# A change to a kernel

A Trainium2 kernel in raw Bass. Each change is traced through the code before it is run; then its result is given, and at the end why.

## The inputs

From the reference program:

~~~python
kernel_name = 'mk_decoder_postln_d4_seqx_r8_efa6a5'
~~~

The reference program's inputs, by name, type and shape:

~~~text
x: float32 [8, 256, 128]
ctx_1024: float32 [8, 64, 128]
mask_BxS2_ik0: int32 [8, 64]
mask_BxS2_bf1: bool [8, 64]
L0_attn_Wq: float32 [128, 128]
L0_attn_Wk: float32 [128, 128]
L0_attn_Wv: float32 [128, 128]
L0_attn_W_G: float32 [128, 128]
L0_attn_W_O: float32 [128, 128]
L0_xattn_Wq: float32 [128, 128]
L0_xattn_bq: float32 [128]
L0_xattn_Wk: float32 [128, 128]
L0_xattn_bk: float32 [128]
L0_xattn_Wv: float32 [128, 128]
L0_xattn_bv: float32 [128]
L0_xattn_Wo: float32 [128, 128]
L0_xattn_bo: float32 [128]
L0_ffn_Wr: float32 [128, 8]
L0_ffn_br: float32 [8]
L0_ffn_W1: float32 [8, 128, 512]
L0_ffn_b1: float32 [8, 512]
L0_ffn_W2: float32 [8, 512, 128]
L0_ffn_b2: float32 [8, 128]
L1_attn_Wq: float32 [128, 128]
L1_attn_bq: float32 [128]
L1_attn_Wk: float32 [128, 128]
L1_attn_bk: float32 [128]
L1_attn_Wv: float32 [128, 128]
L1_attn_bv: float32 [128]
L1_attn_W1: float32 [128, 128]
L1_attn_b1: float32 [128]
L1_attn_W2: float32 [512, 128]
L1_attn_b2: float32 [512]
L1_attn_W3: float32 [128, 512]
L1_attn_b3: float32 [128]
L1_xattn_key_matrix: float32 [128, 128]
L1_xattn_value_matrix: float32 [128, 128]
L1_ffn_Wr: float32 [128, 8]
L1_ffn_br: float32 [8]
L1_ffn_W1: float32 [8, 128, 256]
L1_ffn_b1: float32 [8, 256]
L1_ffn_W2: float32 [8, 256, 128]
L1_ffn_b2: float32 [8, 128]
L2_attn_Wq: float32 [128, 128]
L2_attn_Wk: float32 [128, 128]
L2_attn_Wv: float32 [128, 128]
L2_xattn_Wq: float32 [128, 128]
L2_xattn_bq: float32 [128]
L2_xattn_Wk: float32 [128, 128]
L2_xattn_bk: float32 [128]
L2_xattn_Wv: float32 [128, 128]
L2_xattn_bv: float32 [128]
L2_xattn_Wo: float32 [128, 128]
L2_xattn_bo: float32 [128]
L2_ffn_base_w: float32 [128, 128]
L2_ffn_base_b: float32 [128]
L2_ffn_gate_w: float32 [10, 128]
L2_ffn_lora_A: float32 [8, 16, 128]
L2_ffn_lora_B: float32 [8, 128, 16]
L3_attn_w_qkv: float32 [128, 3072]
L3_attn_w_out: float32 [1024, 128]
L3_attn_b_out: float32 [128]
L3_attn_ln_gamma: float32 [128]
L3_attn_ln_beta: float32 [128]
L3_xattn_Wq: float32 [128, 128]
L3_xattn_bq: float32 [128]
L3_xattn_Wk: float32 [128, 128]
L3_xattn_bk: float32 [128]
L3_xattn_Wv: float32 [128, 128]
L3_xattn_bv: float32 [128]
L3_xattn_Wo: float32 [128, 128]
L3_xattn_bo: float32 [128]
L3_ffn_weight: float32 [128, 128]
L3_ffn_gamma: float32 [128]
L3_ffn_beta: float32 [128]
~~~

## The kernel

This version passes the check below. Parts that the changes do not touch are left out, as marked.

~~~python
import numpy as np
import concourse.bass as bass
from concourse import mybir
from contextlib import ExitStack
ALU = mybir.AluOpType
ACT = mybir.ActivationFunctionType
AX = mybir.AxisListType
F32 = mybir.dt.float32
BF16 = mybir.dt.bfloat16
I32 = mybir.dt.int32
U32 = mybir.dt.uint32
U8 = mybir.dt.uint8
B, S, D, SK = 8, 256, 128, 64
P = 128
BATCHES_PER_STEP = 4
NB = BATCHES_PER_STEP
STEPS = B // NB
NC = NB // 2
# ... lines 19 to 25 stand in the diff
     ("L0_xattn_Wq", 128), ("L0_xattn_Wk", 128), ("L0_xattn_Wv", 128), ("L0_xattn_Wo", 128), ("L0_ffn_Wr", 8)],
    [("L0_ffn_W1", 8 * 512)],
# ... lines 28 to 60 left out
R_AT, R_TOTAL = spots(ROWS)
GAMMA = [1.0 - 2.0 ** (-5.0 - h) for h in range(8)]
def bf16_parts(value):
    parts = []
    for _ in range(3):
        part = (np.array(value, np.float32).view(np.uint32) & np.uint32(0xFFFF0000)).view(np.float32)
        parts.append(float(part))
        value = value - float(part)
    assert value == 0
    return parts
class Psum:
    def __init__(self, banks, full, read):
        self.banks, self.full, self.read_ = banks, full, read
        self.reset()
    def reset(self):
        self.next, self.place, self.uses, self.last, self.open = 0, {}, [0] * 8, [None] * 8, set()
    def take(self, pe, name, n=1):
# ... lines 78 to 90 left out
    def view(self, name):
        k, n, _ = self.place[name]
        return self.banks[:, k] if n == 1 else self.banks[:, k:k + n]
    def filled(self, name):
        self.open.discard(name)
        return self.full[self.place[name][0]]
    def made(self, name):
        k, _, count = self.place[name]
        return self.full[k], count
    def copied(self, name):
        k, _, count = self.place[name]
        return self.read_[k], count
class Own:
    def __init__(self, eng, step_sem, psum, sig):
        self.eng, self.step_sem, self.psum, self.sig = eng, step_sem, psum, sig
        self.count, self.last = {}, (step_sem, 0)
    def _next(self, sem, name):
        self.count[name] = self.count.get(name, 0) + 1
        self.last = (sem, self.count[name])
        return sem
    def step(self):
        return self._next(self.step_sem, "step")
    def flag(self, name):
        return self._next(self.sig(name), name)
    def read(self, product):
        self.last = self.psum.copied(product)
        return self.last[0]
    def own(self):
        return self.last
def decoder(nc, x, ctx_t, ctx_d, keep0, keep3, weights, bcols, rows, b2s, out):
    ctx = ExitStack()
    with ctx:
        sb = lambda n, s, d=F32: ctx.enter_context(nc.sbuf_tensor(n, s, d))
        sem = lambda n: ctx.enter_context(nc.semaphore(n))
# ... lines 125 to 127 left out
        setup_step, heads_made = sem("setup_step"), sem("heads_made")
        bank_full = [sem(f"bank_full{k}") for k in range(8)]
        bank_read = [sem(f"bank_read{k}") for k in range(8)]
        pe_step, dve_step, act_step, pool_step = (sem(n) for n in ("pe_step", "dve_step", "act_step", "pool_step"))
        loaded = sem("loaded")
        signals = {}
        def sig(name):
            if name not in signals:
                signals[name] = sem(name)
            return signals[name]
        psum = Psum(ctx.enter_context(nc.psum_tensor("banks", [P, 8, CH], F32)), bank_full, bank_read)
        WS = sb("WS", [P, W_TOTAL])
        W = lambda n: WS[:, W_AT[n][0]:W_AT[n][0] + W_AT[n][1]]
        BC = sb("BC", [P, B_TOTAL])
        bcol = lambda n, j=0: BC[:, B_AT[n][0] + j:B_AT[n][0] + j + 1]
        RW = sb("RW", [P, R_TOTAL])
        row = lambda n: RW[:, R_AT[n][0]:R_AT[n][0] + R_AT[n][1]]
        B2 = sb("B2", [8, 2, D])
        ident = sb("ident", [P, P])
        ident16 = sb("ident16", [P, P], BF16)
        ones16 = sb("ones16", [P, P], BF16)
        ones32 = sb("ones32", [P, 32])
        decay = sb("decay", [P, 8, S])
# ... lines 151 to 157 stand in the diff
        XALL = sb("XALL", [P, B * S // P, D])
        ABSMAX = sb("ABSMAX", [P, B * S // P])
        X = sb("X", [P, NT, D])
        R = sb("R", [P, NT, D])
        XB = sb("XB", [P, NT, D])
        XT = sb("XT", [P, T])
        CT = sb("CT", [P, NB, SK])
# ... lines 165 to 170 stand in the diff
        rstd = sb("rstd", [P, 16])
        ARENA = (nc.sbuf_bytes_remaining - 64) // 4
        arena = sb("arena", [P, ARENA])
        class Carve:
            def __init__(self, top):
                self.top, self.at = top, ARENA if top else 0
# ... lines 177 to 191 left out
        def bc(ap, axis, n):
            a = ap.unsqueeze(axis)
            shape = list(a.shape)
# ... lines 195 to 200 stand in the diff
            @block.sync
            def _(sp):
                sp.dma_start(RW[:], rows.partition_broadcast(P)).then_inc(small_loaded, 16)
                sp.dma_start(BC[:], bcols).then_inc(small_loaded, 16)
                sp.dma_start(B2[:], b2s.rearrange("l e d -> e l d")).then_inc(small_loaded, 16)
                sp.dma_start(XALL[:], x).then_inc(x_loaded, 16)
                for g in range(len(W_COLS)):
                    a, b = GROUP_AT[g], GROUP_AT[g + 1]
                    sp.dma_start(WS[:, a:b], weights[:, a:b]).then_inc(w_loaded[g], 16)
            @block.gpsimd
            def _(pool):
                pool.memset(ident[:], 0.0).then_inc(setup_step, 1)
# ... lines 213 to 218 stand in the diff
                pool.iota(expert[:], [[1, 8]], base=0, channel_multiplier=0,
                          allow_small_or_imprecise_dtypes=True).then_inc(setup_step, 1)
# ... lines 221 to 227 stand in the diff
                                   base=0, channel_multiplier=1).then_inc(setup_step, 1)
                pool.wait_ge(setup_step, 19)
                pool.affine_select(head_of8[:], head_of8[:], pattern=[[-8, 16]], compare_op=ALU.is_ge, fill=0.0,
                                   base=0, channel_multiplier=1).then_inc(setup_step, 1)
                pool.wait_ge(setup_step, 20)
# ... lines 233 to 249 stand in the diff
                for h in range(8):
                    nc.scalar.activation(decay[:, h, :], decay[:, h, :], ACT.Exp,
                                         scale=float(np.log(GAMMA[h]))).then_inc(consts_made, 1)
            @block.vector
            def _(dve):
# ... lines 255 to 260 stand in the diff
            dve.eng.wait_ge(*dve.own())
# ... lines 262 to 281 left out
        def end_sum_dve(dve, L, c, product=None, base=None):
# ... lines 283 to 292 left out
        def end_dve(dve, L, product=None, base=None):
# ... lines 294 to 300 left out
        def end_pe(pe, L, c):
            pe.wait_ge(sig(L + ".x"), c + 1)
            v = psum.take(pe, f"{L}.xT{c}")
            for t in range(4):
                ins = PE.transpose(v[:, tile(t)], X[:, 4 * c + t, :], ident[:])
            ins.then_inc(psum.filled(f"{L}.xT{c}"), 1)
        def end_act(act, L, c):
            act.eng.wait_ge(*psum.made(f"{L}.xT{c}"))
            A.copy(XT[:, chunk(c)], psum.view(f"{L}.xT{c}")).then_inc(act.read(f"{L}.xT{c}"), 1)
        def add_bias_pool(pool, L, before, bias, chunks=range(NC)):
# ... lines 311 to 315 left out
        def project_out_pe(pe, name, src_t, w, c):
            pe.wait_ge(*psum.copied(f"{name}T{c}"))
            v = psum.take(pe, f"{name}.out{c}")
            for t in range(4):
                ins = PE.matmul(v[:, tile(t)], src_t[:, tile(4 * c + t)], w, start=True, stop=True)
            ins.then_inc(psum.filled(f"{name}.out{c}"), 1)
        def turn_pe(pe, name, src, c):
            v = psum.take(pe, f"{name}T{c}")
            for t in range(4):
                ins = PE.transpose(v[:, tile(t)], src[:, 4 * c + t, :], ident[:])
            ins.then_inc(psum.filled(f"{name}T{c}"), 1)
        def move_act(act, product, dst):
            act.eng.wait_ge(*psum.made(product))
            v = psum.view(product)
            A.copy(dst, v).then_inc(act.read(product), 1)
# ... lines 331 to 493 left out
        def retention_pool(pool):
            def head_rstd(b):
                pool.eng.wait_ge(sig("ret.hvar"), b + 1)
                part = slice(16 * (b % 2), 16 * (b % 2) + 16)
# ... lines 498 to 503 left out
            for k in range(PAIRS):
                b, hp = divmod(k, 4)
# ... lines 506 to 511 left out
                G.tensor_tensor(ret.KM[:, k % 4], bc(ret.KT[:, b * S:b * S + S], 1, 2),
                                bc(head_of16[:, 2 * hp:2 * hp + 2], 2, S), ALU.mult).then_inc(pool.flag("ret.km"), 1)
            for b in range(NB):
# ... lines 515 to 544 stand in the diff
                pe.wait_ge(w_loaded[self.group], 16)
                v = psum.take(pe, f"{L}.k")
                PE.matmul(v[:, 0:NB * SK], self.w("Wk"), CT[:].rearrange("p b k -> p (b k)"),
                          start=True, stop=True).then_inc(psum.filled(f"{L}.k"), 1)
                self.values_pe(pe, 0)
            def queries_pe(self, pe, c):
                x_t_ready(pe, self.before, c)
# ... lines 552 to 632 stand in the diff
                pe.wait_ge(*psum.copied(f"{L}.pv{b}"))
                v = psum.take(pe, f"{L}.pn{b}")
                for t in range(2):
                    for half in range(2):
                        ins = PE.transpose(v[:, tile(2 * t + half)], self.PV[:, half, tile(t)], ident[:])
                ins.then_inc(psum.filled(f"{L}.pn{b}"), 1)
            def turn_out_pe(self, pe, c):
# ... lines 640 to 711 stand in the diff
                L = self.L
                self.out_dve(dve, NB - 2)
# ... lines 714 to 723 left out
            def start_dve(self, dve):
                L = self.L
                dve.eng.wait_ge(*dve.own())
# ... lines 727 to 734 stand in the diff
                kt = self.KT.rearrange("p b k -> p (b k)")
                if self.keep is not None:
# ... lines 737 to 749 left out
            def queries_dve(self, dve, c):
                L = self.L
# ... lines 752 to 767 stand in the diff
                if b >= 2:
                    dve.eng.wait_ge(*psum.made(f"{L}.pv{b - 2}"))
                v = psum.view(f"{L}.v{b}")[:, 0:D].rearrange("p (a j w) -> p a j w", j=2, w=8)
                bias = row(self.p + "_bv").rearrange("p (a j w) -> p a j w", j=2, w=8)
# ... lines 772 to 776 left out
            def out_dve(self, dve, b):
                L = self.L
                dve.eng.wait_ge(*psum.made(f"{L}.pn{b}"))
                v = psum.view(f"{L}.pn{b}").rearrange("p (a x) -> p a x", x=32)
                rc = self.rc[:, b % 2].rearrange("p a (b j) -> p (a b) j", j=2)
                dve.eng.wait_ge(*dve.own())
                V.reciprocal(rc, v[:, :, 16:18]).then_inc(dve.step(), 1)
                dve.eng.wait_ge(*dve.own())
                o = self.O[:, 2 * b:2 * b + 2].rearrange("p t (a j w) -> p (t a) j w", j=2, w=8)
                V.tensor_tensor(o, v[:, :, 0:16].rearrange("p a (j w) -> p a j w", j=2), bc(rc, 3, 8),
                                ALU.mult).then_inc(dve.read(f"{L}.pn{b}"), 1)
# ... lines 788 to 801 left out
            def spread_pool(self, pool, b):
# ... lines 803 to 811 stand in the diff
            pass
        class Moe:
            def __init__(self, L, prefix, before, top, group1, group2, J, b2, top2, skip=0):
# ... lines 815 to 925 left out
            def exp_act(self, act, c):
                act.eng.wait_ge(sig(self.L + ".shifted"), c + 1)
                A.activation(self.EL[:, ctiles(c)], self.EL[:, ctiles(c)], ACT.Exp).then_inc(act.flag(self.L + ".exp"), 1)
# ... lines 929 to 1053 left out
        def cosine_pe(pe, c, between=nothing):
# ... lines 1055 to 1110 left out
        def turn_probs_pe(pe, name, src, local, b, ready, count):
            pe.wait_ge(sig(ready), count)
            v = psum.take(pe, f"{name}.pT{b}")
            for kt in range(2):
                for t in range(2):
                    ins = PE.transpose(v[:, kt * S + t * P:kt * S + t * P + P], src[:, 2 * local + t, tile(kt)], ident[:])
            ins.then_inc(psum.filled(f"{name}.pT{b}"), 1)
        def cosine_act(act, c, between=nothing):
# ... lines 1119 to 1158 left out
        def cosine_dve(dve, c, between=nothing):
# ... lines 1160 to 1226 left out
        def one_pe(pe, c, between=nothing):
# ... lines 1228 to 1256 left out
        def one_act(act, c, between=nothing):
# ... lines 1258 to 1271 left out
        def one_dve(dve, c, between=nothing):
# ... lines 1273 to 1622 left out
        GROUPS = NB * 8
        class big:
# ... lines 1625 to 1628 left out
            mx = a(4, 2)
            HL = a(2, 2 * P, dt=BF16)
# ... lines 1631 to 1637 stand in the diff
            pe.wait_ge(w_loaded[6], 16)
            wq = W("L3_attn_w_qkv")
# ... lines 1640 to 1683 left out
            def values(n):
# ... lines 1685 to 1687 left out
                for kt in range(2):
                    for h in range(4):
                        PE.matmul(v[32 * h:32 * h + 32, 0:S], big.VV[:, n % 4, kt, 32 * h:32 * h + 32],
                                  big.E[:, n % 2, h, kt, :], start=kt == 0, stop=kt == 1)
                for h in range(4):
# ... lines 1693 to 1698 stand in the diff
            project(2)
            shifts(0)
            for n in range(GROUPS + 1):
                if n + 1 < GROUPS:
                    maxima(n + 1)
                if n < GROUPS:
# ... lines 1705 to 1727 stand in the diff
                    act.eng.wait_ge(*psum.made(f"big.e{n - 4}.1"))
# ... lines 1729 to 1732 left out
                A.copy(big.QK16[:, n % 2], v).then_inc(act.flag("big.qk16"), 1)
                A.copy(big.QK[:, n % 4], v).then_inc(act.read(f"big.qk{n}"), 1)
# ... lines 1735 to 1762 left out
        def big_dve(dve):
            def maxima(n):
                mx = big.mx.rearrange("p h t -> p t h")
                dve.eng.wait_ge(*dve.own())
                for pair in range(2):
                    dve.eng.wait_ge(*psum.made(f"big.m{n}.{pair}"))
                    v = psum.view(f"big.m{n}.{pair}").rearrange("p h (t k) -> p h t k", t=2)
                    V.tensor_reduce(big.mx[:, 2 * pair:2 * pair + 2], v, AX.X, ALU.max,
                                    negate=True).then_inc(dve.read(f"big.m{n}.{pair}"), 1)
# ... lines 1772 to 1776 left out
                V.tensor_tensor(shift_parts[:, n % 2, :, :, 1], mx, shift_parts[:, n % 2, :, :, 0],
                                ALU.subtract).then_inc(dve.flag("big.shift"), 1)
            def divide(n):
                b, g = divmod(n, 8)
                dve.eng.wait_ge(*dve.own())
                dve.eng.wait_ge(*psum.made(f"big.o{n}"))
# ... lines 1783 to 1789 stand in the diff
                    maxima(n + 1)
                if n in (19, 21, 23):
                    big_norm_dve(dve, 0, (n - 19) // 2)
                if n >= 1:
                    divide(n - 1)
                if n >= 9 and n % 8 == 1:
                    big_bias_dve(dve, n // 8 - 1)
        def big_bias_dve(dve, b):
            dve.eng.wait_ge(*psum.made(f"big.out{b}"))
            v = psum.view(f"big.out{b}")[:, 0:2 * P].rearrange("p (t d) -> p t d", t=2)
            V.tensor_tensor(R[:, 2 * b:2 * b + 2], v, bc(row("L3_attn_b_out"), 1, 2),
                            ALU.add).then_inc(dve.read(f"big.out{b}"), 1)
        def big_norm_dve(dve, c, part):
# ... lines 1803 to 1805 left out
            if part == 1:
                norm_apply(dve, c, r, y, "bign")
                dve.eng.wait_ge(*dve.own())
                V.tensor_tensor(y, y, bc(row("L3_attn_ln_gamma"), 1, 4), ALU.mult).then_inc(dve.step(), 1)
                dve.eng.wait_ge(*dve.own())
                V.tensor_tensor(y, y, bc(row("L3_attn_ln_beta"), 1, 4), ALU.add).then_inc(dve.step(), 1)
                dve.eng.wait_ge(*dve.own())
                V.tensor_tensor(r, y, X[:, ctiles(c)], ALU.add).then_inc(dve.step(), 1)
                end_sum_dve(dve, "big", c)
            if part == 2:
                end_norm_dve(dve, "big", c)
        def big_last_sum_dve(dve):
            big_bias_dve(dve, NB - 1)
            big_norm_dve(dve, 1, 0)
        def big_last_norm_dve(dve):
            big_norm_dve(dve, 1, 1)
            big_norm_dve(dve, 1, 2)
# ... lines 1823 to 1847 left out
        NCH = B // 2
# ... lines 1849 to 1861 left out
        def last_ffn():
# ... lines 1863 to 1865 left out
            with nc.Block(no_gpsimd_drain=True) as block:
# ... lines 1867 to 1957 left out
                def _(sp):
                    for c in range(NCH):
                        sp.wait_ge(sig("last.out"), c + 1)
                        sp.dma_start(out[:, ctiles(c), :], last.OUT[:, c]).then_inc(x_stored, 16)
                    sp.wait_ge(x_stored, 16 * NCH)
        def clear_counts():
            counts = sorted(s.num for s in bank_full + bank_read + [pe_step, dve_step, act_step, pool_step, loaded]
                            + list(signals.values()))
# ... lines 1966 to 1975 stand in the diff
                def _(sp):
                    sp.dma_start(CT[:], ctx_t[:, bass.ds(step * NB, NB), :]).then_inc(loaded, 16)
# ... lines 1978 to 1983 stand in the diff
                    x0.pe(eng, retention_last_out_pe)
# ... lines 1985 to 2074 left out
~~~

## The check

Each version is built for the chip and then run in the instruction-level simulator with its race detector on. The run must end, and the outputs must be finite and agree with the reference within bounds. A version can fail by a data race, a semaphore race, a deadlock, NaN or inf, wrong values, a read of memory that it has not written, or a refusal by the build. The simulator fills memory that was never written with NaN and refuses most reads of bytes that still belong to an earlier tile.

## Change 1, to the kernel above

~~~diff
--- before.py
+++ after.py
@@ -19,7 +19,7 @@
 T = NB * S
 NT = T // P
 CH = 512
-LOADS = 4
+LOADS = 8
 EPS = 1e-5
 W_COLS = [
     [("L0_attn_Wq", 128), ("L0_attn_Wk", 128), ("L0_attn_Wv", 128), ("L0_attn_W_G", 128), ("L0_attn_W_O", 128),
@@ -151,7 +151,12 @@
         head_of8 = sb("head_of8", [P, 16])
         head_of16 = sb("head_of16", [P, 8])
         shift_parts = sb("shift_parts", [P, 2, 2, 4, 32], BF16)
-        fills = sb("fills", [3, 2])
+        head_shifts = sb("head_shifts", [P, 2, 2, 4, 32], BF16)
+        fills = sb("fills", [P, 2])
+        fill_rows = sb("fill_rows", [P, 3])
+        head_in_group = sb("head_in_group", [P, 4])
+        shift_rows = sb("shift_rows", [P, 4])
+        pick_heads = sb("pick_heads", [P, 2, 2, SK], BF16)
         expert = sb("expert", [P, 8])
         minus_half = sb("minus_half", [P, 32])
         zeros = sb("zeros", [P, S])
@@ -165,6 +170,8 @@
         CD = sb("CD", [P, NB, 2 * SK])
         KEEP0 = sb("KEEP0", [P, NB, SK], I32)
         KEEP3 = sb("KEEP3", [P, NB, SK], U8)
+        KEEPC0 = sb("KEEPC0", [P, NB], I32)
+        KEEPC3 = sb("KEEPC3", [P, NB], U8)
         st = sb("st", [P, 16, 6])
         mv = sb("mv", [P, 16, 2])
         var = sb("var", [P, 16])
@@ -195,6 +202,7 @@
             shape[axis] = n
             return a.broadcast_to(shape)
         tile = lambda t: slice(t * P, (t + 1) * P)
+        row_group = lambda j: slice(32 * j, 32 * j + 32)
         chunk = lambda c: slice(c * CH, (c + 1) * CH)
         ctiles = lambda c: slice(4 * c, 4 * c + 4)
         with nc.Block(no_gpsimd_drain=True) as block:
@@ -213,6 +221,7 @@
                 pool.memset(head_of8[:], 1.0).then_inc(setup_step, 1)
                 pool.memset(head_of16[:], 0.0).then_inc(setup_step, 1)
                 pool.memset(shift_parts[:], 0.0).then_inc(setup_step, 1)
+                pool.memset(head_shifts[:], 0.0).then_inc(setup_step, 1)
                 pool.memset(ones32[:], 1.0).then_inc(setup_step, 1)
                 pool.memset(minus_half[:], -0.5).then_inc(setup_step, 1)
                 pool.memset(zeros[:], 0.0).then_inc(setup_step, 1)
@@ -221,7 +230,6 @@
                 for h in range(8):
                     pool.iota(decay[:, h, :], [[1, S]], base=0, channel_multiplier=-1,
                               allow_small_or_imprecise_dtypes=True).then_inc(setup_step, 1)
-                pool.memset(fills[:], 0.0).then_inc(setup_step, 1)
                 pool.memset(ones16[:], 1.0).then_inc(setup_step, 1)
                 pool.wait_ge(setup_step, 18)
                 pool.affine_select(ident[:], ident[:], pattern=[[-1, P]], compare_op=ALU.not_equal, fill=1.0,
@@ -233,17 +241,11 @@
                 pool.affine_select(head_of8[:], head_of8[:], pattern=[[8, 16]], compare_op=ALU.is_ge, fill=0.0,
                                    base=7, channel_multiplier=-1).then_inc(setup_step, 1)
                 pool.tensor_copy(ident16[:], ident[:]).then_inc(setup_step, 1)
-                for col, value in enumerate((1e9, 1e8)):
-                    for j, part in enumerate(bf16_parts(value)):
-                        pool.wait_ge(setup_step, 22 + 3 * col + j)
-                        pool.affine_select(fills[:, col:col + 1], fills[:, col:col + 1], pattern=[[0, 1]],
-                                           compare_op=ALU.not_equal, fill=part, base=-j,
-                                           channel_multiplier=1).then_inc(setup_step, 1)
                 pool.wait_ge(consts_made, 8)
                 for h in range(8):
                     pool.affine_select(decay[:, h, :], decay[:, h, :], pattern=[[1, S]], compare_op=ALU.is_ge,
                                        fill=0.0, base=0, channel_multiplier=-1).then_inc(setup_step, 1)
-                pool.wait_ge(setup_step, 36)
+                pool.wait_ge(setup_step, 30)
             @block.scalar
             def _(act):
                 act.wait_ge(setup_step, 17)
@@ -255,6 +257,25 @@
                 dve.wait_ge(setup_step, 22)
                 nc.vector.tensor_reduce(head_of16[:], head_of8[:].rearrange("p (h b) -> p h b", b=2), AX.X,
                                         ALU.add).then_inc(heads_made, 1)
+                nc.vector.tensor_reduce(head_in_group[:], head_of8[:].rearrange("p (j i) -> p i j", i=4), AX.X,
+                                        ALU.add).then_inc(heads_made, 1)
+                eye = ident[:].rearrange("p (j n i) -> p j n i", j=4, i=4)
+                nc.vector.tensor_reduce(shift_rows[:], eye[:, :, 0:3].rearrange("p j n i -> p i j n"), AX.XY,
+                                        ALU.add).then_inc(heads_made, 1)
+                nc.vector.tensor_reduce(fill_rows[:], eye[:, :, 0, 0:3].rearrange("p j i -> p i j"), AX.X,
+                                        ALU.add).then_inc(heads_made, 1)
+                dve.wait_ge(heads_made, 4)
+                nc.vector.tensor_copy(pick_heads[:].rearrange("p a h k -> p (a h) k"),
+                                      bc(shift_rows[:], 2, SK)).then_inc(heads_made, 1)
+                for col, value in enumerate((1e9, 1e8)):
+                    fill, (high, middle, low) = fills[:, col:col + 1], bf16_parts(value)
+                    nc.vector.tensor_scalar(fill, fill_rows[:, 0:1], high, None, ALU.mult).then_inc(heads_made, 1)
+                    dve.wait_ge(heads_made, 6 + 3 * col)
+                    nc.vector.scalar_tensor_tensor(fill, fill_rows[:, 1:2], middle, fill, ALU.mult,
+                                                   ALU.add).then_inc(heads_made, 1)
+                    dve.wait_ge(heads_made, 7 + 3 * col)
+                    nc.vector.scalar_tensor_tensor(fill, fill_rows[:, 2:3], low, fill, ALU.mult,
+                                                   ALU.add).then_inc(heads_made, 1)
                 dve.wait_ge(small_loaded, 48)
         V, A, G, PE = nc.vector, nc.scalar, nc.gpsimd, nc.tensor
         def norm_stats(dve, c, src, name, eps):
@@ -515,30 +536,94 @@
                 head_rstd(b)
             norm_rstd(pool, 0, "ret")
         class Cross:
-            def __init__(self, L, prefix, before, top, group, keep, fill, ends_in_next=False, last=False):
+            def __init__(self, L, prefix, before, top, group, keep, keepc, fill, ends_in_next=False, last=False):
                 self.L, self.p, self.before, self.group = L, prefix, before, group
-                self.keep, self.fill = keep, fill
+                self.keep, self.keepc, self.fill = keep, keepc, fill
                 self.ends_in_next, self.last = ends_in_next, last
+                self.parts = 2 if keep is None else 3
                 a = Carve(top)
                 self.QT = a(T)
                 self.KT = a(NB, SK)
-                self.KM = a(2, 16, SK)
+                self.KM = a(NB, 4, SK)
                 self.VB = a(2, 8, 32)
-                self.SS = a(3, 16, SK)
-                self.ET = a(2, 8, 2, P)
+                self.E = a(2, 8, S)
+                self.HL = a(2, S, dt=BF16)
                 self.PV = a(2, S)
                 self.O = R
                 self.OT = self.QT
-                self.mx = a(2, 16)
+                self.mx, self.rest = a(4, 2, 4), a(4, 2, 4)
                 self.rc = a(2, 2, 16)
                 self.keepf = a(NB, SK)
+                self.keepcf, self.fillc = a(NB), a(NB)
                 self.fillr = a(NB, SK, dt=BF16)
             def w(self, n):
                 return W(f"{self.p}_{n}")
             def pe(self, pe, out_before=None):
+                L = self.L
                 self.start_pe(pe)
                 self.queries_pe(pe, 0)
-                self.rounds_pe(pe, 0, NT, out_before)
+                self.maxima_pe(pe, 0)
+                if out_before:
+                    out_before(pe)
+                self.maxima_pe(pe, 1)
+                self.shifts_pe(pe, 0)
+                self.values_pe(pe, 1)
+                self.scores_pe(pe, 0)
+                end_pe(pe, self.before, 1)
+                self.queries_pe(pe, 1)
+                self.maxima_pe(pe, 2)
+                self.shifts_pe(pe, 1)
+                self.probs_pe(pe, 0)
+                self.scores_pe(pe, 1)
+                self.values_pe(pe, 2)
+                self.maxima_pe(pe, 3)
+                self.shifts_pe(pe, 2)
+                self.turn_probs_pe(pe, 0)
+                self.probs_pe(pe, 1)
+                self.scores_pe(pe, 2)
+                self.values_pe(pe, 3)
+                self.shifts_pe(pe, 3)
+                self.turn_probs_pe(pe, 1)
+                self.probs_pe(pe, 2)
+                self.scores_pe(pe, 3)
+                self.turn_out_pe(pe, 0)
+                self.turn_probs_pe(pe, 2)
+                project_out_pe(pe, f"{L}.o", self.OT, self.w("Wo"), 0)
+                self.probs_pe(pe, 3)
+                self.turn_probs_pe(pe, 3)
+                self.turn_out_pe(pe, 1)
+                if not self.last:
+                    end_pe(pe, L, 0)
+                project_out_pe(pe, f"{L}.o", self.OT, self.w("Wo"), 1)
+                if not self.ends_in_next and not self.last:
+                    end_pe(pe, L, 1)
+            def chunk_pe(self, pe, c):
+                L = self.L
+                self.queries_pe(pe, c)
+                b = 2 * c
+                self.maxima_pe(pe, b)
+                if c == 0:
+                    self.values_pe(pe, 1)
+                self.maxima_pe(pe, b + 1)
+                self.shifts_pe(pe, b)
+                self.scores_pe(pe, b)
+                self.shifts_pe(pe, b + 1)
+                self.probs_pe(pe, b)
+                self.scores_pe(pe, b + 1)
+                self.turn_probs_pe(pe, b)
+                self.probs_pe(pe, b + 1)
+                if c == 0:
+                    self.values_pe(pe, 2)
+                    self.turn_probs_pe(pe, b + 1)
+                    self.values_pe(pe, 3)
+                else:
+                    self.turn_out_pe(pe, 0)
+                    self.turn_probs_pe(pe, b + 1)
+                    project_out_pe(pe, f"{L}.o", self.OT, self.w("Wo"), 0)
+                    self.turn_out_pe(pe, 1)
+                    end_pe(pe, L, 0)
+                    project_out_pe(pe, f"{L}.o", self.OT, self.w("Wo"), 1)
+                    end_pe(pe, L, 1)
             def start_pe(self, pe):
                 L = self.L
                 pe.wait_ge(loaded, LOADS * 16)
@@ -552,81 +637,66 @@
                 v = psum.take(pe, f"{self.L}.q{c}")
                 PE.matmul(v, self.w("Wq"), XT[:, chunk(c)], start=True, stop=True)\
                     .then_inc(psum.filled(f"{self.L}.q{c}"), 1)
-            def chunk_pe(self, pe, c):
-                self.queries_pe(pe, c)
-                self.rounds_pe(pe, 4 * c, 4 * c + 4)
-            def rounds_pe(self, pe, first, last, out_before=None):
-                L = self.L
-                self.scores_pe(pe, first)
-                self.scores_pe(pe, first + 1)
-                if out_before:
-                    out_before(pe)
-                for t in range(first, last + 2):
-                    if t == 0:
-                        self.values_pe(pe, 1)
-                    if t + 2 < last:
-                        self.scores_pe(pe, t + 2)
-                    if t < last:
-                        self.turn_pe(pe, t)
-                    if t % 2 == 0 and t > first:
-                        self.probs_pe(pe, t // 2 - 1)
-                    if t % 2 == 1 and t > first + 1:
-                        self.turn_probs_pe(pe, (t - 3) // 2)
-                    if t % 2 == 1 and 3 <= t < 2 * NB - 1 and first == 0:
-                        self.values_pe(pe, (t + 1) // 2)
-                    if t == 1 and last == NT:
-                        end_pe(pe, self.before, 1)
-                        self.queries_pe(pe, 1)
-                    if t == NT - 1:
-                        self.turn_out_pe(pe, 0)
-                    if t == NT:
-                        project_out_pe(pe, f"{L}.o", self.OT, self.w("Wo"), 0)
-                if last == NT:
-                    self.turn_out_pe(pe, 1)
-                    if not self.last:
-                        end_pe(pe, L, 0)
-                    project_out_pe(pe, f"{L}.o", self.OT, self.w("Wo"), 1)
-                    if not self.ends_in_next and not self.last:
-                        end_pe(pe, L, 1)
             def values_pe(self, pe, b):
                 v = psum.take(pe, f"{self.L}.v{b}")
                 PE.matmul(v[:, 0:D], CD[:, b, :], self.w("Wv"), start=True, stop=True)\
                     .then_inc(psum.filled(f"{self.L}.v{b}"), 1)
-            def scores_pe(self, pe, t):
-                L, b = self.L, t // 2
-                if t % 4 == 0:
-                    pe.wait_ge(*psum.copied(f"{L}.q{t // 4}"))
-                if t % 2 == 0:
-                    pe.wait_ge(sig(L + ".km"), b + 1)
-                    if self.keep is not None and t == 0:
-                        pe.wait_ge(sig(L + ".fill"), 1)
-                v = psum.take(pe, f"{L}.s{t}", 2)
-                for half in range(2):
-                    km = self.KM[:, b % 2, 8 * half:8 * half + 8, :].rearrange("p h k -> p (h k)")
-                    ins = PE.matmul(v[:, half], self.QT[:, tile(t)], km, start=True, stop=self.keep is None)
-                    if self.keep is not None:
-                        ins = PE.matmul(v[:, half].rearrange("p (h k) -> p h k", h=8), ones16[0:3, :],
-                                        bc(self.fillr[0:3, b, :], 1, 8), start=False, stop=True)
-                ins.then_inc(psum.filled(f"{L}.s{t}"), 1)
-            def turn_pe(self, pe, t):
-                L = self.L
-                pe.wait_ge(sig(L + ".exp"), t + 1)
-                v = psum.take(pe, f"{L}.eT{t}", 2)
-                e = self.SS[:, t % 3].rearrange("p (a h) k -> p a (h k)", a=8)
-                for pair in range(8):
-                    ins = PE.transpose(v[:, pair // 4, tile(pair % 4)], e[:, pair, :], ident[:])
-                ins.then_inc(psum.filled(f"{L}.eT{t}"), 1)
+            def maxima_pe(self, pe, b):
+                L = self.L
+                if b % 2 == 0:
+                    pe.wait_ge(*psum.copied(f"{L}.q{b // 2}"))
+                pe.wait_ge(sig(L + ".km"), b + 1)
+                if self.keep is not None and b == 0:
+                    pe.wait_ge(sig(L + ".fill"), 1)
+                for pair in range(2):
+                    v = psum.take(pe, f"{L}.m{b}.{pair}", 2)
+                    for t in range(2):
+                        if self.keep is not None:
+                            for j in range(2):
+                                of = row_group(2 * pair + j)
+                                PE.matmul(v[:, j, t * S:t * S + S].rearrange("p (n k) -> p n k", k=SK), ones16[of, :],
+                                          bc(self.fillr[of, b, :], 1, 4), start=True, stop=False)
+                        for j in range(2):
+                            of = row_group(2 * pair + j)
+                            ins = PE.matmul(v[:, j, t * S:t * S + S], self.QT[of, tile(2 * b + t)],
+                                            self.KM[of, b].rearrange("p h k -> p (h k)"),
+                                            start=self.keep is None, stop=True)
+                    ins.then_inc(psum.filled(f"{L}.m{b}.{pair}"), 1)
+            def shifts_pe(self, pe, b):
+                L = self.L
+                pe.wait_ge(sig(L + ".shift"), b + 1)
+                v = psum.take(pe, f"{L}.hT{b}")
+                for t in range(2):
+                    ins = PE.transpose(v.bitcast(BF16)[:, tile(t)],
+                                       head_shifts[:, b % 2, t].rearrange("p j w -> p (j w)"), ident16[:])
+                ins.then_inc(psum.filled(f"{L}.hT{b}"), 1)
+            def scores_pe(self, pe, b):
+                L = self.L
+                pe.wait_ge(*psum.copied(f"{L}.hT{b}"))
+                for pair in range(2):
+                    v = psum.take(pe, f"{L}.s{b}.{pair}", 2)
+                    for hp in range(2):
+                        for j in range(2):
+                            of = row_group(2 * pair + j)
+                            PE.matmul(v[:, j, hp * S:hp * S + S], pick_heads[of, hp].rearrange("p h k -> p (h k)"),
+                                      self.HL[of, b % 2], start=True, stop=False)
+                        for j in range(2):
+                            of = row_group(2 * pair + j)
+                            ins = PE.matmul(v[:, j, hp * S:hp * S + S],
+                                            self.KM[of, b, 2 * hp:2 * hp + 2].rearrange("p h k -> p (h k)"),
+                                            self.QT[of, b * S:b * S + S], start=False, stop=True)
+                    ins.then_inc(psum.filled(f"{L}.s{b}.{pair}"), 1)
             def probs_pe(self, pe, b):
                 L = self.L
                 pe.wait_ge(*psum.copied(f"{L}.v{b}"))
-                pe.wait_ge(*psum.copied(f"{L}.eT{2 * b}"))
-                pe.wait_ge(*psum.copied(f"{L}.eT{2 * b + 1}"))
+                pe.wait_ge(*psum.copied(f"{L}.s{b}.0"))
+                pe.wait_ge(*psum.copied(f"{L}.s{b}.1"))
                 v = psum.take(pe, f"{L}.pv{b}")
                 for half in range(2):
                     for j in range(4):
                         pair = 4 * half + j
                         ins = PE.matmul(v[32 * j:32 * j + 32, half * S:half * S + S], self.VB[:, b % 2, pair, :],
-                                        self.ET[:, b % 2, pair].rearrange("p t q -> p (t q)"), start=True, stop=True)
+                                        self.E[:, b % 2, pair], start=True, stop=True)
                 ins.then_inc(psum.filled(f"{L}.pv{b}"), 1)
             def turn_probs_pe(self, pe, b):
                 L = self.L
@@ -640,72 +710,96 @@
                 pe.wait_ge(*psum.copied(f"{self.L}.pn{2 * c + 1}"))
                 turn_pe(pe, f"{self.L}.o", self.O, c)
             def act(self, act):
-                self.rounds_act(act, 0, NT)
+                L = self.L
+                self.shift_act(act, 0)
+                self.exp_act(act, 0)
+                end_act(act, self.before, 1)
+                self.shift_act(act, 1)
+                self.copy_act(act, 0)
+                self.exp_act(act, 1)
+                self.shift_act(act, 2)
+                self.copy_act(act, 1)
+                self.exp_act(act, 2)
+                self.shift_act(act, 3)
+                self.copy_act(act, 2)
+                self.exp_act(act, 3)
+                move_act(act, f"{L}.oT0", self.OT[:, chunk(0)])
+                self.copy_act(act, 3)
+                move_act(act, f"{L}.oT1", self.OT[:, chunk(1)])
+                if not self.last:
+                    end_act(act, L, 0)
+                if not self.ends_in_next and not self.last:
+                    end_act(act, L, 1)
             def chunk_act(self, act, c):
-                self.rounds_act(act, 4 * c, 4 * c + 4)
-            def rounds_act(self, act, first, last):
-                L = self.L
-                self.exp_act(act, first)
-                for t in range(first, last):
-                    if t + 1 < last:
-                        self.exp_act(act, t + 1)
-                    act.eng.wait_ge(*psum.made(f"{L}.eT{t}"))
-                    v = psum.view(f"{L}.eT{t}").rearrange("p a (j q) -> p (a j) q", j=4)
-                    if t >= 4:
-                        act.eng.wait_ge(*psum.made(f"{L}.pv{t // 2 - 2}"))
-                    A.copy(self.ET[:, (t // 2) % 2, :, t % 2], v).then_inc(act.read(f"{L}.eT{t}"), 1)
-                    if t == 1 and last == NT:
-                        end_act(act, self.before, 1)
-                    if t % 2 == 0 and t > first:
-                        self.copy_act(act, t // 2 - 1)
-                if last == NT:
+                L, b = self.L, 2 * c
+                self.shift_act(act, b)
+                self.exp_act(act, b)
+                self.shift_act(act, b + 1)
+                self.copy_act(act, b)
+                self.exp_act(act, b + 1)
+                if c == 0:
+                    self.copy_act(act, b + 1)
+                else:
+                    self.copy_act(act, b + 1)
                     move_act(act, f"{L}.oT0", self.OT[:, chunk(0)])
-                self.copy_act(act, last // 2 - 1)
-                if last == NT:
                     move_act(act, f"{L}.oT1", self.OT[:, chunk(1)])
-                    if not self.last:
-                        end_act(act, L, 0)
-                    if not self.ends_in_next and not self.last:
-                        end_act(act, L, 1)
+                    end_act(act, L, 0)
+                    end_act(act, L, 1)
+            def shift_act(self, act, b):
+                L = self.L
+                if b >= 2:
+                    act.eng.wait_ge(*psum.made(f"{L}.s{b - 2}.1"))
+                act.eng.wait_ge(*psum.made(f"{L}.hT{b}"))
+                A.copy(self.HL[:, b % 2], psum.view(f"{L}.hT{b}").bitcast(BF16)[:, 0:S])\
+                    .then_inc(act.read(f"{L}.hT{b}"), 1)
+            def exp_act(self, act, b):
+                L = self.L
+                if b >= 2:
+                    act.eng.wait_ge(*psum.made(f"{L}.pv{b - 2}"))
+                bias = 0.0 if self.keep is None else self.fillc[:, b:b + 1]
+                if self.keep is not None and b == 0:
+                    act.eng.wait_ge(sig(L + ".fill"), 1)
+                for pair in range(2):
+                    act.eng.wait_ge(*psum.made(f"{L}.s{b}.{pair}"))
+                    A.activation(self.E[:, b % 2, 4 * pair:4 * pair + 4].rearrange("p n q -> p (n q)"),
+                                 psum.view(f"{L}.s{b}.{pair}").rearrange("p j x -> p (j x)"), ACT.Exp,
+                                 bias=bias).then_inc(act.read(f"{L}.s{b}.{pair}"), 1)
             def copy_act(self, act, b):
                 if b >= 1:
                     act.eng.wait_ge(*psum.made(f"{self.L}.pn{b - 1}"))
                 move_act(act, f"{self.L}.pv{b}", self.PV.rearrange("p a q -> p (a q)"))
-            def exp_act(self, act, t):
-                act.eng.wait_ge(*psum.copied(f"{self.L}.s{t}"))
-                e = self.SS[:, t % 3]
-                A.activation(e, e, ACT.Exp).then_inc(act.flag(self.L + ".exp"), 1)
             def dve(self, dve, sum_before, norm_before):
-                L = self.L
                 self.start_dve(dve)
                 self.queries_dve(dve, 0)
-                for t in range(NT):
-                    if t >= 5 and t % 2 == 1:
-                        self.out_dve(dve, (t - 5) // 2)
-                    self.shift_dve(dve, t)
-                    if t == 0:
-                        sum_before()
-                    if t == 1:
-                        norm_before()
-                        self.values_dve(dve, 1)
-                    if t == 2:
-                        self.queries_dve(dve, 1)
-                    if t >= 4 and t % 2 == 0:
-                        self.values_dve(dve, t // 2)
+                self.maxima_dve(dve, 0)
+                sum_before()
+                self.maxima_dve(dve, 1)
+                norm_before()
+                self.values_dve(dve, 1)
+                self.queries_dve(dve, 1)
+                self.maxima_dve(dve, 2)
+                self.values_dve(dve, 2)
+                self.maxima_dve(dve, 3)
+                self.out_dve(dve, 0)
+                self.values_dve(dve, 3)
+                self.out_dve(dve, 1)
                 self.end_dve(dve)
             def chunk_dve(self, dve, c, between=lambda t: None):
                 self.queries_dve(dve, c)
-                for t in range(4 * c, 4 * c + 4):
-                    self.shift_dve(dve, t)
-                    if t == 1:
-                        self.values_dve(dve, 1)
-                    between(t)
+                self.maxima_dve(dve, 2 * c)
                 if c == 0:
+                    self.values_dve(dve, 1)
+                between(0)
+                self.maxima_dve(dve, 2 * c + 1)
+                between(1)
+                if c == 0:
+                    between(2)
                     self.out_dve(dve, 0)
                     self.values_dve(dve, 2)
-                    between(4)
+                    between(3)
                     self.out_dve(dve, 1)
                     self.values_dve(dve, 3)
+                    between(4)
                 else:
                     self.end_dve(dve)
             def end_dve(self, dve):
@@ -727,8 +821,11 @@
                 if self.keep is not None:
                     dve.eng.wait_ge(loaded, LOADS * 16)
                     V.tensor_scalar(self.keepf, self.keep[:], 0.0, None, ALU.not_equal).then_inc(dve.step(), 1)
+                    V.tensor_scalar(self.keepcf, self.keepc[:], 0.0, None, ALU.not_equal).then_inc(dve.step(), 1)
                     dve.eng.wait_ge(*dve.own())
-                    V.tensor_scalar(self.fillr[0:3], self.keepf[0:3], 1.0, fills[:, self.fill:self.fill + 1],
+                    V.tensor_scalar(self.fillc, self.keepcf, 1.0, self.fill, ALU.subtract, ALU.mult).then_inc(dve.step(), 1)
+                    col = 0 if self.fill == 1e9 else 1
+                    V.tensor_scalar(self.fillr, self.keepf, 1.0, fills[:, col:col + 1],
                                     ALU.subtract, ALU.mult).then_inc(dve.flag(L + ".fill"), 1)
                 dve.eng.wait_ge(*psum.made(f"{L}.k"))
                 v = psum.view(f"{L}.k")
@@ -752,16 +849,29 @@
                 dve.eng.wait_ge(*psum.made(f"{L}.q{c}"))
                 V.tensor_scalar(self.QT[:, chunk(c)], psum.view(f"{L}.q{c}"), bcol(self.p + "_bq"), 8 ** -0.5,
                                 ALU.add, ALU.mult).then_inc(dve.read(f"{L}.q{c}"), 1)
-            def shift_dve(self, dve, t):
-                L = self.L
-                dve.eng.wait_ge(*psum.made(f"{L}.s{t}"))
-                v = psum.view(f"{L}.s{t}").rearrange("p a (h k) -> p (a h) k", h=8)
-                V.tensor_reduce(self.mx[:, t % 2], v, AX.X, ALU.max).then_inc(dve.step(), 1)
-                dve.eng.wait_ge(*dve.own())
-                if t >= 3:
-                    dve.eng.wait_ge(*psum.made(f"{L}.eT{t - 3}"))
-                V.tensor_tensor(self.SS[:, t % 3], v, bc(self.mx[:, t % 2], 2, SK), ALU.subtract)\
-                    .then_inc(dve.read(f"{L}.s{t}"), 1)
+            def maxima_dve(self, dve, b):
+                L = self.L
+                dve.eng.wait_ge(*dve.own())
+                for pair in range(2):
+                    dve.eng.wait_ge(*psum.made(f"{L}.m{b}.{pair}"))
+                    v = psum.view(f"{L}.m{b}.{pair}").rearrange("p j (n k) -> p (j n) k", k=SK)
+                    V.tensor_reduce(self.mx[:, 2 * pair:2 * pair + 2].rearrange("p j t i -> p (j t i)"), v, AX.X, ALU.max,
+                                    negate=True).then_inc(dve.read(f"{L}.m{b}.{pair}"), 1)
+                if b >= 2:
+                    dve.eng.wait_ge(*psum.made(f"{L}.hT{b - 2}"))
+                parts = [head_shifts[:, b % 2, :, :, 4 * p:4 * p + 4].rearrange("p t j i -> p j t i")
+                         for p in range(self.parts)]
+                dve.eng.wait_ge(*dve.own())
+                V.tensor_copy(parts[0], self.mx).then_inc(dve.step(), 1)
+                dve.eng.wait_ge(*dve.own())
+                if self.parts == 3:
+                    V.tensor_tensor(self.rest, self.mx, parts[0], ALU.subtract).then_inc(dve.step(), 1)
+                    dve.eng.wait_ge(*dve.own())
+                    V.tensor_copy(parts[1], self.rest).then_inc(dve.step(), 1)
+                    dve.eng.wait_ge(*dve.own())
+                    V.tensor_tensor(parts[2], self.rest, parts[1], ALU.subtract).then_inc(dve.flag(L + ".shift"), 1)
+                else:
+                    V.tensor_tensor(parts[1], self.mx, parts[0], ALU.subtract).then_inc(dve.flag(L + ".shift"), 1)
             def values_dve(self, dve, b):
                 L = self.L
                 dve.eng.wait_ge(*psum.made(f"{L}.v{b}"))
@@ -803,9 +913,7 @@
                 L = self.L
                 if b == 0:
                     pool.eng.wait_ge(*psum.copied(f"{L}.k"))
-                if b >= 2:
-                    pool.eng.wait_ge(*psum.made(f"{L}.s{2 * b - 3}"))
-                G.tensor_tensor(self.KM[:, b % 2], bc(self.KT[:, b, :], 1, 16), bc(head_of8[:], 2, SK),
+                G.tensor_tensor(self.KM[:, b], bc(self.KT[:, b, :], 1, 4), bc(head_in_group[:], 2, SK),
                                 ALU.mult).then_inc(pool.flag(L + ".km"), 1)
         MAIN_ROUNDS = 11
         def nothing(i):
@@ -1631,7 +1739,7 @@
             E = a(2, 4, 2, S)
             ES = a(2, 4, S)
             rc = a(S)
-            OT = a(2, 8, S)
+            OT = a(4, S)
             Y = XB
         def big_pe(pe):
             head = lambda h: slice(32 * h, 32 * h + 32)
@@ -1693,6 +1801,19 @@
                     ins = PE.matmul(v[32 * h:32 * h + 32, S:2 * S], ones32[:], big.ES[:, n % 2, h, :],
                                     start=True, stop=True)
                 ins.then_inc(psum.filled(f"big.o{n}"), 1)
+            def output(n):
+                b, g = divmod(n, 8)
+                if g == 0:
+                    psum.take(pe, f"big.out{b}")
+                v = psum.view(f"big.out{b}")
+                pe.wait_ge(*psum.copied(f"big.o{n}"))
+                for t in range(2):
+                    ins = PE.matmul(v[:, tile(t)], big.OT[:, n % 4, tile(t)], W("L3_attn_w_out")[:, tile(g)],
+                                    start=g == 0 and t == 0, stop=g == 7, skip_group_check=True)
+                if g == 7:
+                    ins.then_inc(psum.filled(f"big.out{b}"), 1)
+                else:
+                    ins.then_inc(sig("big.added"), 1)
             project(0)
             maxima(0)
             project(1)
@@ -1705,23 +1826,15 @@
                     scores(n)
                 if n >= 1:
                     values(n - 1)
-                if n >= 9 and n % 8 == 1:
-                    big_output_pe(pe, n // 8 - 1)
+                if n >= 2:
+                    output(n - 2)
                 if n + 3 < GROUPS:
                     project(n + 3)
                 if n + 1 < GROUPS:
                     shifts(n + 1)
                 if n == 25:
                     end_pe(pe, "big", 0)
-            big_output_pe(pe, NB - 1)
-        def big_output_pe(pe, b):
-            pe.wait_ge(*psum.copied(f"big.o{8 * b + 7}"))
-            v = psum.take(pe, f"big.out{b}")
-            for t in range(2):
-                for g in range(8):
-                    ins = PE.matmul(v[:, tile(t)], big.OT[:, b % 2, g, tile(t)], W("L3_attn_w_out")[:, tile(g)],
-                                    start=g == 0, stop=g == 7)
-            ins.then_inc(psum.filled(f"big.out{b}"), 1)
+            output(GROUPS - 1)
         def big_act(act):
             def copies(n):
                 if n >= 4:
@@ -1783,7 +1896,10 @@
                 v = psum.view(f"big.o{n}")
                 V.reciprocal(big.rc, v[:, S:2 * S]).then_inc(dve.step(), 1)
                 dve.eng.wait_ge(*dve.own())
-                V.tensor_tensor(big.OT[:, b % 2, g], v[:, 0:S], big.rc, ALU.mult).then_inc(dve.read(f"big.o{n}"), 1)
+                if n >= 4:
+                    done, h = divmod(n - 4, 8)
+                    dve.eng.wait_ge(*(psum.made(f"big.out{done}") if h == 7 else (sig("big.added"), 7 * done + h + 1)))
+                V.tensor_tensor(big.OT[:, n % 4], v[:, 0:S], big.rc, ALU.mult).then_inc(dve.read(f"big.o{n}"), 1)
             maxima(0)
             for n in range(GROUPS + 1):
                 if n + 1 < GROUPS:
@@ -1966,10 +2082,10 @@
             assert counts == list(range(counts[0], counts[-1] + 1))
             nc.sync.sem_clear(range(counts[0], counts[-1] + 1))
             nc.all_engine_barrier(sem_only=True)
-        x0 = Cross("x0", "L0_xattn", "ret", True, 0, KEEP0, 0, ends_in_next=True)
+        x0 = Cross("x0", "L0_xattn", "ret", True, 0, KEEP0, KEEPC0, 1e9, ends_in_next=True)
         moe1 = Moe("moe1", "L1_ffn", "one", True, 4, 4, 2, 1, False, cos.WORDS)
-        x2 = Cross("x2", "L2_xattn", "spm", True, 5, None, 0)
-        x3 = Cross("x3", "L3_xattn", "big", True, 6, KEEP3, 1, last=True)
+        x2 = Cross("x2", "L2_xattn", "spm", True, 5, None, None, 0.0)
+        x3 = Cross("x3", "L3_xattn", "big", True, 6, KEEP3, KEEPC3, 1e8, last=True)
         with nc.Fori(0, STEPS) as step:
             with nc.Block(no_gpsimd_drain=True) as block:
                 @block.sync
@@ -1978,6 +2094,11 @@
                     sp.dma_start(CD[:], ctx_d[:, bass.ds(step * NB, NB), :]).then_inc(loaded, 16)
                     sp.dma_start(KEEP0[:], keep0[bass.ds(step * NB, NB), :].partition_broadcast(P)).then_inc(loaded, 16)
                     sp.dma_start(KEEP3[:], keep3[bass.ds(step * NB, NB), :].partition_broadcast(P)).then_inc(loaded, 16)
+                    for half in range(2):
+                        keys = slice(64 * half, 64 * half + 64)
+                        with nc.allow_non_contiguous_dma(reason="the masks, keys on partitions"):
+                            sp.dma_start(KEEPC0[keys], keep0[bass.ds(step * NB, NB), :].rearrange("b k -> k b")).then_inc(loaded, 16)
+                            sp.dma_start(KEEPC3[keys], keep3[bass.ds(step * NB, NB), :].rearrange("b k -> k b")).then_inc(loaded, 16)
                 @block.tensor
                 def _(eng):
                     retention_pe(eng)
~~~

### Trace

1. The hunks, in order.
 - `LOADS` 4 to 8.
 - New persistent tiles: `head_shifts`, `fills` on 128 rows, `fill_rows`, `head_in_group`, `shift_rows`, `pick_heads`, `KEEPC0`, `KEEPC3`.
 - Setup: `head_shifts` memset in, `fills` memset and six selects out, final wait 36 to 30. DVE builds the constants on `heads_made`.
 - `Cross`: scores transposed, with products `m`, `hT`, `s`, and signals `.shift`, `.km`, `.fill`. `KM`, `E`, `HL`, `mx`, `rest` reshaped. PE, ACT and DVE orders rewritten.
 - `big`: `OT` to 4 slots, `output(n)` each round into one held bank, new signal `big.added`.
 - Four more DMAs per step.

2. Setup counts. ident, head_of8, head_of16, shift_parts, head_shifts, ones32, minus_half, zeros make 8; expert 9; eight iotas 17; ones16 18. ACT's `wait_ge(setup_step, 17)` covers the last iota. The selects give 19, 20, 21, `ident16` 22, and decay 23 to 30, so the final 30 is exact. DVE waits 22 before reading `head_of8` and `ident`.

3. `heads_made`. Four reduces give 4, then `wait_ge(heads_made, 4)`, and `pick_heads` is 5. Column 0: 6, wait 6, 7, wait 7, 8. Column 1: 9, wait 6+3=9, 10, wait 10, 11. Each in-place read of `fill` follows its wait.

4. Constant values. `head_in_group[p,i]` is 1 where (p//8)%4==i. `eye` has index 32j+4n+i, so `shift_rows` is 1 where p%32<12 and p%4==i. `fill_rows` marks p%32==i for i of 0 to 2. `fills` then holds the three parts in rows 0, 1, 2 of each 32-row group and zero elsewhere. `ones16[of,:]` over 32 rows sums to the whole fill.

5. Loads. CT, CD, KEEP0, KEEP3 and two halves of two masks make 8 DMAs, 128 increments, equal to `LOADS * 16`. Intermediate counts are never waited on. Destinations [64, 4] match the source "k b". `keepcf` is read after `wait_ge(*dve.own())`, which follows both compares.

6. Does ACT see `fillc`? It waits `.fill`, raised by the later `fillr` write. DVE is a strict FIFO by the Trainium skill's PSUM page, but that page alone does not promise visibility. The kernel's own big `maxima` uses two reduces on different semaphores and waits only for the last, so both orders rest on in-order completion. ACT also first needs `m0`, `.shift` and `hT0`, and DVE waits `dve.own()` in `maxima_dve` after `fillc`. That chain orders it.

7. Maxima. For group g=2*pair+j, QT [32,128] times KM [32,256] gives queries by (i,k) in bank j at t*256. The view is (j t i) by k, matching `mx` (4,2,4). `negate=True` stores minus the maximum. Row tile g writes only bank j of its product, as the skill's rule for row tiles needs. t=1's start clears the bank's bits only after t=0's groups have finished.

8. Shifts. Part p of head i sits in w=4p+i. After the transpose, row 32j+4p+i of `HL` holds it, and `pick_heads[of, hp]` sums rows with i=2hp+h into partitions (h,k). KM[of,b,2hp:2hp+2] by QT adds the scores. The start matmul and its adder run per hp, so no open group is cleared. `E` index is 4*pair+2j+hp = head//2, the pair `VB` uses. The mask bias on (h,k) partitions matches `KEEPC`, loaded in both halves.

9. x2 has `parts` 2 while `pick_heads` still picks w 8 to 11. Who wrote those? The x0 third parts. Is a stale value harmful? It is common to all keys of one query and head, so the softmax cancels it. It is tiny when a row has an unmasked key. Only a fully masked row, with maximum near -1e9, could leave a large third part. The inputs are left out; this stays a small risk.

10. Reuse. `head_shifts[b%2]` waits for `hT{b-2}`. `HL` waits for `s{b-2}.1`; `E` for `pv{b-2}`; `PV` for `pn{b-1}`. `KM` has four slots, so the dropped wait is not needed. `OT` aliases `QT`: chunk 0 is overwritten after `exp_act(1)` waited for s1, and chunk 1 after `exp_act(3)`.

11. Queue orders in `pe`. DVE's m0, sum, m1, v1, q1, m2, v2, m3, out0, v3, out1 each read a product that PE issues without needing the DVE item itself. ACT's shift0, exp0, xT1, shift1, copy0, exp1, shift2, copy1, exp2 match PE's hT0, s0, xT1, hT1, pv0, s1, hT2, pv1, s2. At the tail, pv2, s3, oT0, pn2, out0, pv3, pn3, oT1 match copy2, exp3, oT0, copy3, oT1.

12. `maxima_pe(1)` needs `.km` at 2 before DVE reaches `norm_before`. Pool's order in `Cross` is left out. If it serves `spread_pool(1)` before anything waiting on `norm_before`, this closes; after only `sum_before` it also closes, since `out_before` precedes m1 on PE. It cannot be closed further.

13. Chunked form. PE's m0, v1, m1, s0, pv0, s1, pn0, pv1, v2, pn1, v3 match DVE's m0, v1, m1, out0, v2, out1, v3. `between(3)` now follows `out_dve(0)`, which writes `R[:,0:2]`, chunk 0; the callback's body is left out. In chunk 1, pn3 comes before out0, and neither waits on a read of the other.

14. big. `output(n)` waits for `copied(big.o{n})`, the increment of the write to slot n%4. `divide(4)` waits `added` 1; `divide(11)` is h=7, `made(out0)`; `divide(12)` waits 7+0+1=8, which is output(8); `divide(31)` waits for output(27): 21+3+1=25. Each b adds seven counts, so these are exact. The last is output(31), before `big_last_sum_dve`.

15. The accumulation. Only g=0, t=0 starts, clearing the whole bank; t=1 then finds clear bits and overwrites, as the PSUM page says. Later g add. The bank is held for eight rounds. `take` is cut, but `open` and its discard in `filled` show unfinished products are tracked. Round 9 fills out0 and DVE reads it in round 9 after `divide(8)`, which needs output(4) only. No cycle.

16. Space. `Cross` drops 8192+12288+16384 bytes and gains 4096+16384+1024 plus little. `big.OT` falls by 12288. Persistent growth is about 1.7 KiB, taken from the arena; the other phases' total cannot be formed.

17. No certain fault was found. The riskiest new access is the held `big.out` bank with the 4-slot `OT`, closed by the `7 * done + h + 1` wait and `start=g == 0 and t == 0`. Residual risks are Pool's unseen order, bank choice around the open bank, and arena space. The version is expected to pass.

Verdict before the run: it passes the check (chance of passing: 76 in 100).

### Result

The version failed with a data race.

~~~text
RaceCondition: Single-core race (core 0)
WRITE(arena) without proper synchronization with prior op READ(arena) which is PE instruction #2654, but this WRITE is only synchronized with PE instructions through #2653.
Prior Instruction I-4063 :  PE Matmult wait:S[bank_read6]>=78 out=[dt.float32@banks_set+512:[[4096, 128], [1, 128]]] in=[dt.float32@WS_set+20378:[[21274, 128], [1, 128]], dt.float32@arena_set+10760:[[18776, 128], [1, 128]]] start_tensor_calc=False stop_tensor_calc=False tile_size=(128, 128) tile_position=(0, 0) 
Current Instruction I-7571 : DVE TensorScalarPtr wait:S[loaded]>=128 out=[dt.float32@arena_set+10712:[[18776, 128], [1, 256]]] in=[dt.uint8@KEEP3_set:[[256, 128], [1, 256]], 0] op0=AluOpType.not_equal reverse0=False op1=AluOpType.bypass reverse1=False apply_transpose=False is_tensor_scalar_addr=False is_scalar_tensor_tensor=False is_tensor_tensor_scan=False negate_second_output=False  update:S[dve_step]++1
~~~

## Trying a fix

The DVE write I-7571 is the `keepf` compare of x3's `start_dve`: it reads KEEP3 and fills arena columns 10712 to 10967. The tiles listed from `QT` through `keepf` take 8064 columns, and 18776 - 8064 = 10712. PE #2654 likely is `output(30)` for t=0, reading `big.OT` slot 2 at 10760. The new order issues it after `values(31)`, whose `made(big.o31)` is the last PE fact `divide(31)` gains. The `big.added` wait there reaches only `output(27)`, and `made(big.out3)` comes later, in `big_last_sum_dve`. So the per-round outputs set off the race. DVE must know that outputs 30 and 31 are done before x3 writes. Waiting at the end of `big_dve` covers `fillc` and `fillr` too.

~~~diff
--- before.py
+++ after.py
@@ -1911,4 +1911,5 @@
                 if n >= 9 and n % 8 == 1:
                     big_bias_dve(dve, n // 8 - 1)
+            dve.eng.wait_ge(*psum.made(f"big.out{NB - 1}"))
         def big_bias_dve(dve, b):
             dve.eng.wait_ge(*psum.made(f"big.out{b}"))
~~~

`output(31)` raises `big.out3` and follows `output(30)` on PE, so the wait covers every read of `big.OT`. It needs only `divide(31)`, already issued on DVE, so no cycle appears. No count or space changes. Writes of `mx`, `rest`, `rc` and `PV` follow later PE products and are already ordered. The remaining risk is another overlap after this point, in x3 or the last feed-forward, or wrong values that the race report hid. Chance of passing: 80 in 100.

The patched version deadlocked.

~~~text
DeadlockException: Deadlock detected!
simulate(): machine quiescent with 20 timeline(s) still parked — deadlock:
  core 0 I-4073: parked on DeviceAcquire { device: Engine { engine: PE, component: WAIT_STAGE }, role: OTHER, parts: DeviceParts { mask: 65535, mode: 0 } }
  core 0 I-4073: parked on SemWait { wait: SyncWait { sync_type: semaphore, id: 122, ant_name: Some("bank_read1"), wait_mode: sem_ge_imm, wait_value: Some(47), wait_reg: None }, receive_overhead_ns: 29 }
  core 0 I-4075: parked on DeviceAcquire { device: Engine { engine: PE, component: WAIT_STAGE }, role: OTHER, parts: DeviceParts { mask: 65535, mode: 0 } }
  core 0 I-5461: parked on SemWait { wait: SyncWait { sync_type: semaphore, id: 117, ant_name: Some("bank_full4"), wait_mode: sem_ge_imm, wait_value: Some(92), wait_reg: None }, receive_overhead_ns: 8 }
[cut]
~~~

### A second try, on top of the first

The `keepf` race is not reported again; a deadlock that it likely hid now shows. The first wait cannot cause it, since `output(31)` needs only `divide(31)`. PE parks at I-4073, shortly after I-4063, on `bank_read1` reaching 47. Bank 1 holds `big.out3` (the race message's output at banks+512), so 47 is likely the DVE read of that product. That read is `big_bias_dve(dve, NB - 1)`, called as `sum_before`, after `start_dve`, `queries_dve(0)` and `maxima_dve(0)`. These need k, v0, q0 and m0, for which PE takes seven banks; one lands on bank 1. The early held bank closes the cycle. ACT, parked on `bank_full4`, likely waits downstream. DVE has to read `big.out3` before any x3 product.

~~~diff
--- before.py
+++ after.py
@@ -1911,5 +1911,5 @@
                 if n >= 9 and n % 8 == 1:
                     big_bias_dve(dve, n // 8 - 1)
-            dve.eng.wait_ge(*psum.made(f"big.out{NB - 1}"))
+            big_bias_dve(dve, NB - 1)
         def big_bias_dve(dve, b):
             dve.eng.wait_ge(*psum.made(f"big.out{b}"))
@@ -1933,5 +1933,4 @@
                 end_norm_dve(dve, "big", c)
         def big_last_sum_dve(dve):
-            big_bias_dve(dve, NB - 1)
             big_norm_dve(dve, 1, 0)
         def big_last_norm_dve(dve):
~~~

`big_bias_dve` still waits for `big.out3`, so the arena race stays closed, and bank 1 is released before `start_dve`. The product is read once, so the bank counts do not change. `start_dve` waits on `dve.own()`, which then covers the new R write before the norm reads it. The risks are an earlier use of R tiles 6 and 7 in a cut part, a further bank cycle in x3, and values not yet compared. Chance of passing: 80 in 100.

The patched version passed the check.

The run confirms that reading `big.out3` at the end of `big_dve` clears both failures; the patched version was not run on a chip. That bank 1's holder blocked a take of x3 rests on left-out lines. "DVE has to read `big.out3` before any x3 product" is too strong: the read has to precede the DVE wait that this take feeds. The patch cures the fault and gives up little overlap: `k`, `q0` and `m0` follow `output(31)` on PE, so only the mask writes of `start_dve` could run before the last outputs, and those were the race.

## Why change 1 failed

Engines are ordered only by semaphores, as the Trainium skill's overview says, so a wait placed after a write on its own engine does not protect that write. The code and the message carry the rest.

Before the change, the wait for the last output also stood after `start_dve`. What protected these lines was placement: the mask tiles likely lay over `big.E`, whose last reader `values(31)` is covered by `made("big.o31")`. The resized carves moved them over `big.OT`. The first try's "So the per-round outputs set off the race" is wrong: before the change, `big_output_pe(pe, NB - 1)` read all eight groups of the last batch behind `values(31)` too.

The second rule concerns banks. A held bank has to be read before its reading engine waits for a product whose take may need that bank. The change likely broke this: `big.out3` takes its bank at `output(24)`, in round 26 of the loop, where it took it after the loop.

A chip has the same unordered write; how often it would corrupt a result is not run.

The trace in hindsight. Step 14 ended "The last is output(31), before `big_last_sum_dve`". That holds for `big.out3` itself, but `dve` runs `self.start_dve(dve)`, `queries_dve` and `maxima_dve(dve, 0)` before `sum_before()`, and `start_dve` writes the arena. Step 10 checked reuse only inside `Cross`. Step 16 treated the resized carves as a space total, not as moved addresses that may overlap the previous phase's tiles. Step 17 called the 4-slot `OT` closed by the `7 * done + h + 1` wait, but that wait orders only reuse by `divide`, not the next phase's write over it.

For the deadlock, step 11 matched the order of products and left out the banks that their takes wait for. Step 15 wrote "No cycle" after tracing `out0`, which DVE reads inside `big_dve`. The last bank, `out3`, was read only in the next phase, behind x3's `maxima_dve(dve, 0)`.

Printed lines would have shown the missing wait and the late read, though neither the overlap nor the bank, since the arena's size, the start of `big`'s carve and the choice made by `take` are not printed.

In the passing kernel the old sizes put `keepf` 11872 words below the arena top. With an arena about 400 words larger that is near 7300, inside `big.E` as reckoned back from `OT` at 10248.

Step 9's worry about x2's stale third parts, and step 12's about Pool's order, met no failure: the patched version keeps both.

To carry over. When a change resizes tiles carved from a shared arena, recompute the offsets of the next phase's earliest writes. Check each against the previous phase's last readers, using only waits that stand before that write on its own engine. When it holds a PSUM bank longer, check that the bank's reader does not first wait for a product that may need the bank.
